# A change to a kernel

A Trainium2 kernel in raw Bass for eight cores. Each change is traced through the code before it is run; then its result is given, and at the end why.

## The inputs

From the reference program:

~~~python
kernel_name = 'mk_xattn_ffn_d4_seqx_r8_328d9b'
~~~

The reference program's inputs, by name, type and shape, before any split over the cores:

~~~text
x: float32 [32, 64, 128]
ctx_1024: float32 [32, 64, 128]
mask_BxS2_if0: int32 [32, 64]
L0_xattn_Wq: float32 [128, 128]
L0_xattn_bq: float32 [128]
L0_xattn_Wk: float32 [128, 128]
L0_xattn_bk: float32 [128]
L0_xattn_Wv: float32 [128, 128]
L0_xattn_bv: float32 [128]
L0_xattn_Wo: float32 [128, 128]
L0_xattn_bo: float32 [128]
L0_ffn_U1: float32 [128, 32]
L0_ffn_V1: float32 [32, 512]
L0_ffn_b1: float32 [512]
L0_ffn_U2: float32 [512, 32]
L0_ffn_V2: float32 [32, 128]
L0_ffn_b2: float32 [128]
L1_xattn_W_ih: float32 [512, 256]
L1_xattn_W_hh: float32 [512, 128]
L1_xattn_b_ih: float32 [512]
L1_xattn_b_hh: float32 [512]
L1_xattn_Wq: float32 [128, 128]
L1_xattn_Wout: float32 [128, 256]
L1_xattn_b_out: float32 [128]
L1_ffn_up: float32 [8, 256, 128]
L1_ffn_gate: float32 [8, 256, 128]
L1_ffn_down: float32 [8, 128, 256]
L1_ffn_router: float32 [8, 128]
L1_ffn_w_up_s: float32 [256, 128]
L1_ffn_w_gate_s: float32 [256, 128]
L1_ffn_w_down_s: float32 [128, 256]
L2_xattn_igate_kernel: float32 [384, 4]
L2_xattn_igate_bias: float32 [4]
L2_xattn_fgate_kernel: float32 [384, 4]
L2_xattn_fgate_bias: float32 [4]
L2_xattn_outnorm_scale: float32 [128]
L2_ffn_w1: float32 [512, 128]
L2_ffn_conv_w: float32 [512, 1, 3]
L2_ffn_conv_b: float32 [512]
L2_ffn_w2: float32 [128, 512]
L3_xattn_Wk: float32 [128, 128]
L3_xattn_bk: float32 [128]
L3_xattn_Wv: float32 [128, 128]
L3_xattn_bv: float32 [128]
L3_xattn_Wq: float32 [128, 128]
L3_xattn_bq: float32 [128]
L3_xattn_Woff: float32 [80, 128]
L3_xattn_boff: float32 [80]
L3_xattn_Wo: float32 [128, 128]
L3_xattn_bo: float32 [128]
L3_ffn_Wr: float32 [128, 8]
L3_ffn_rb: float32 [8]
L3_ffn_W1: float32 [8, 128, 256]
L3_ffn_W2: float32 [8, 256, 128]
L3_ffn_W3: float32 [8, 128, 256]
L3_ffn_Ws1: float32 [128, 256]
L3_ffn_Ws2: float32 [256, 128]
L3_ffn_Ws3: float32 [128, 256]
~~~

## The kernel

This version passes the check below. Parts that the changes do not touch are left out, as marked.

~~~python
import numpy as np
import concourse.bass as bass
import concourse.mybir as mybir
from concourse.bass_utils import run_bass_kernel_spmd
from contextlib import ExitStack
F32 = mybir.dt.float32
BF16 = mybir.dt.bfloat16
I32 = mybir.dt.int32
ALU = mybir.AluOpType
ACT = mybir.ActivationFunctionType
AX = mybir.AxisListType
NCORES = 8
B_ALL, T, D = 32, 64, 128
B = B_ALL // NCORES
TOK = B * T
LN_EPS, HEAD_EPS = 1e-5, 1e-6
GE = "sem-ge"
MAGIC = 1.5 * 2.0 ** 23
BIG = 1e30
SPLIT = T // 2
# ... lines 21 to 23 left out
NB = B * SPLIT
E, HID = 8, 256
KH = HID // 128
FF, RANK = 512, 32
FB = FF // 128
R, DR = 16, 8
GRP = T // 4
NH, DH = 4, 32
HEADS, HD, NK = 16, 8, 5
HH = HEADS // 2
PTS = HEADS * NK
PAIRS = B // 2
def spread(ap, axis, n):
    shape = list(ap.shape)
    return ap.unsqueeze(axis).broadcast_to(shape[:axis] + [n] + shape[axis:])
def cut(i, n):
    return slice(i * n, i * n + n)
# ... lines 41 to 62 left out
def build(nc, w, mask, out):
    ctx = ExitStack()
    with ctx:
        def sb(name, shape, dt=F32):
            return ctx.enter_context(nc.sbuf_tensor(name, shape, dt))
        def sem(name):
            return ctx.enter_context(nc.semaphore(name))
        ps = ctx.enter_context(nc.psum_tensor("ps", [128, 8, 512], F32))
        v, loaded = {}, {}
        tiles = {}
        for pack, parts in PACKS.items():
            tiles[pack] = sb("pack_" + pack, [128, sum(c for _, _, c in parts)])
            loaded[pack] = sem("loaded_" + pack)
# ... lines 76 to 80 left out
        mask_loaded = sem("mask_loaded")
        out_stored = sem("out_stored")
# ... lines 83 to 85 left out
        x = v["x"]
        x_bt = x.rearrange("p (b t) -> p b t", b=B)
        cT = v["cT"]
        ident = v["ident"]
# ... lines 90 to 98 stand in the diff
            counts["v"] += 1
            ins.then_inc(v_step, 1)
        def end(ins):
            return ins.wait_op(v_step, counts["v"], GE)
        def step(ins):
            begin(end(ins))
        def pstep(pool, ins):
            counts["p"] += 1
            ins.then_inc(p_step, 1)
            pool.wait_ge(p_step, counts["p"])
        LNB = 3
        ln_q, ln_r = sb("ln_q", [128, TOK]), sb("ln_r", [128, TOK])
# ... lines 111 to 120 stand in the diff
            yield h + 1
            nc.scalar.activation(ln_r[:, 0:cols], ps[:, LNB, 256:256 + cols], ACT.Sqrt, bias=eps[:, :]).wait_op(ln_var, n + 1, GE).then_inc(ln_std, 1)
        def ln_vector(dve, n, cols, dst):
            begin(nc.vector.reciprocal(ln_r[:, 0:cols], ln_r[:, 0:cols]).wait_op(ln_std, n + 1, GE))
            shape = list(dst.shape)
            c, r = ps[:, LNB, 0:cols], ln_r[:, 0:cols]
            if len(shape) == 3:
                c, r = [a.rearrange("p (a b) -> p a b", a=shape[1]) for a in (c, r)]
            end(nc.vector.tensor_tensor(dst, c, r, ALU.mult)).then_inc(ln_done, 1)
        def drain(work):
            for _ in work:
                pass
        HAT = NK * HH * T
# ... lines 134 to 153 left out
        STEPS = 4 * 4
# ... lines 155 to 162 left out
        (a1_proj_ready, a1_proj_copied, a1_scored, a1_vt_ready, a1_v_copied, a1_max_ready, a1_shifted, a1_exp_ready, a1_rcp_ready,
         a1_prob_ready, a1_turned, a1_pt_copied, a1_attended, a1_o_copied, a1_out_ready, a1_sum_ready) = [sem("a1_" + s) for s in (
             "proj_ready", "proj_copied", "scored", "vt_ready", "v_copied", "max_ready", "shifted", "exp_ready", "rcp_ready",
             "prob_ready", "turned", "pt_copied", "attended", "o_copied", "out_ready", "sum_ready")]
        v8_zeroed, a1_rest_ready, a1_rest_copied = sem("v8_zeroed"), sem("a1_rest_ready"), sem("a1_rest_copied")
        def a1_project_rows(bank, m, rows, t0, t1):
            src = xn if m == A1_Q else cT
# ... lines 170 to 247 left out
        def a1_values(dve, h):
            if h >= 1:
                dve.wait_ge(a1_attended, h)
            for r in range(2):
                half = slice(64 * r, 64 * r + 64)
                src = ps[half, A1_VT, 0:256].rearrange("p (g j d) -> p j g d", g=2, j=4)[:, :, :, 0:DR]
                dst = a1_v8[half, :, r, 0:DR].rearrange("p (j g) d -> p j g d", g=2)
                nc.vector.tensor_copy(dst, src).wait_op(a1_vt_ready, h + 1, GE).then_inc(a1_v_copied, 1)
# ... lines 256 to 258 left out
        def a1_add(dve, part):
            r = ROUNDS[part]
            y = ps[:, A1_OUT, 0:64 * len(r)].rearrange("p (h j x) -> p j h x", j=B, x=STEPS)
            xs = x.rearrange("p (j h x) -> p j h x", j=B, x=STEPS)[:, :, r.start:r.stop, :]
            dve.wait_ge(a1_out_ready, part + 1)
            for j in range(B):
                ins = nc.vector.scalar_tensor_tensor(xs[:, j], y[:, j], v["bo"], xs[:, j], ALU.add, ALU.add)
# ... lines 266 to 269 left out
            end(ins).then_inc(x_done, 1)
# ... lines 271 to 273 left out
        def a1_copy_probs(act, h):
            if h >= 1:
                act.wait_ge(a1_attended, h)
            nc.scalar.copy(a1_pt[:, :, :].rearrange("p a b -> p (a b)"), ps[:, A1_P, :]).wait_op(a1_turned, h + 1, GE).then_inc(a1_pt_copied, 1)
        def a1_copy_attended(act, h):
            act.wait_ge(a1_attended, h + 1)
            for g in range(4):
                for r in range(2):
                    src = ps[32 * r:32 * r + 32, A1_AV, :].rearrange("p (n k g t) -> p n k g t", n=8, k=4, g=4)[:, :, :, g, :]
                    dst = a1_o[32 * g:32 * g + 32, :, cut(h, 64)].rearrange("p k (n q t) -> p q n k t", q=2, t=4)[:, r, :, :, :]
                    nc.scalar.copy(dst, src).then_inc(a1_o_copied, 1)
        def a1_zero_gpsimd(pool):
            nc.gpsimd.memset(a1_v8[:, :, :, :], 0.0).then_inc(v8_zeroed, 1)
        def a1_normalise(engine, h):
            engine.tensor_tensor(a1_e[:, :, :], a1_e[:, :, :], spread(a1_rcp[:, :], 2, 64), ALU.mult).wait_op(a1_rcp_ready, h + 1, GE).then_inc(a1_prob_ready, 1)
        f2_p, f2_h, f2_q = early(TOK)[0:RANK], early(FB, TOK), early(TOK)[0:RANK]
        f2_p_ready, f2_p_copied, f2_h_ready, f2_gelu_ready, f2_q_ready, f2_q_copied, f2_out_ready = [sem("f2_" + s) for s in (
            "p_ready", "p_copied", "h_ready", "gelu_ready", "q_ready", "q_copied", "out_ready")]
        def f2_tensor(pe, at, part):
# ... lines 293 to 296 left out
            nc.tensor.matmul(ps[0:RANK, 7, 0:n].rearrange("p (b t) -> p b t", b=B), v["u1"], xn_bt[:, :, t0:t1], start=True,
                             stop=True).wait_op(ln_done, 2 * part + 2, GE).then_inc(f2_p_ready, 1)
# ... lines 299 to 311 left out
        def f2_vector(dve, at, part):
# ... lines 313 to 320 left out
            xs = x_bt[:, :, t0:t1]
            nc.vector.scalar_tensor_tensor(xs, ps[:, 3, 256:256 + n].rearrange("p (b t) -> p b t", b=B), v["b2"], xs, ALU.add,
                                           ALU.add).wait_op(f2_out_ready, part + 1, GE).then_inc(x_done, 1)
        def f2_scalar(act, at, part):
# ... lines 325 to 328 left out
            for k in range(FB):
                nc.scalar.activation(f2_h[:, k, 0:n], ps[:, 3 + k, 0:n], ACT.Gelu_apprx_tanh,
                                     bias=v["b1"][:, k:k + 1]).wait_op(f2_h_ready, FB * part + k + 1, GE).then_inc(f2_gelu_ready, 1)
        ROUND = 5
        FIRST_ROUND = (0, 2)
        def early_tensor(pe, part):
# ... lines 335 to 365 left out
            for which in (1, 2):
                yield at + 1
                pe.wait_ge(x_done, done(part, which))
# ... lines 369 to 450 left out
        (l_setup, l_scaled, l_pre_ready, l_pre_copied, l_gates_ready, l_tanh_ready, l_uv_ready, l_cell_ready, l_ct_ready, l_tc_ready, l_h_ready, l_scored, l_hp_ready,
         l_max_ready, l_exp_ready, l_pt_ready, l_sum_ready, l_rcp_ready, l_ctx_ready, l_y_ready, l_yt_ready, l_attn_ready, l_hp_copied, l_zeroed) = [sem("l_" + s) for s in (
             "setup", "scaled", "pre_ready", "pre_copied", "gates_ready", "tanh_ready", "uv_ready", "cell_ready", "ct_ready", "tc_ready", "h_ready", "scored", "hp_ready",
             "max_ready", "exp_ready", "pt_ready", "sum_ready", "rcp_ready", "ctx_ready", "y_ready", "yt_ready", "attn_ready", "hp_copied", "zeroed")]
        l_o_ready = sem("l_o_ready")
# ... lines 456 to 483 left out
        def l_pre_tensor(pe):
            have(pe, "lstm")
            nc.tensor.matmul(ps[:, SC, 0:TOK], v["l_wq"], cT, start=True, stop=True).then_inc(l_pre_ready, 1)
# ... lines 487 to 497 left out
            nc.tensor.matmul(ps[:, SC, L_TOTAL:L_TOTAL + 1], v["mean"], l_pone[:, :], start=True, stop=True)
        l_pone = sb("l_pone", [128, 1])
        def l_pre_vector(dve):
            nc.vector.memset(l_pone[:, :], 1.0).then_inc(l_zeroed, 1)
            nc.vector.tensor_scalar(l_cq[:, :], ps[:, SC, 0:TOK], 0.5, None, ALU.mult).wait_op(l_pre_ready, 1, GE).then_inc(l_pre_copied, 1)
# ... lines 503 to 516 left out
        def l_fill(count):
            for _ in range(count):
                nc.tensor.matmul(ps[:, SC, 128:128 + FILL], l_fill16[:, 0:128], l_fill16[:, 0:FILL], start=True, stop=True)
# ... lines 520 to 564 left out
        def l_step_vector(dve, t, meanwhile):
# ... lines 566 to 568 left out
            begin(nc.vector.transpose(l_ot[:, :], l_tt[:, 3, :]).wait_op(l_o_ready, t + 1, GE))
# ... lines 570 to 579 left out
            nc.vector.scalar_tensor_tensor(l_y[:, :], ctxt[t % 2], l_rcp[:, :], l_hp[:, :], ALU.mult, ALU.add).wait_op(l_ctx_ready, t + 1, GE).then_inc(l_y_ready, 1)
            nc.vector.transpose(l_yt[:, :], l_y[:, :]).wait_op(l_y_ready, t + 1, GE).then_inc(l_yt_ready, 1)
            meanwhile(3 * t + 2)
        def l_step_scalar(act, t, meanwhile):
# ... lines 584 to 587 left out
            nc.scalar.activation(l_p[:, :], score, ACT.Exp, bias=l_nmax[:, :], accum_out=l_sum[:, :]).wait_op(l_max_ready, t + 1, GE).then_inc(l_exp_ready, 1)
# ... lines 589 to 591 left out
        GATE_BANK, UP_BANK, MIX_OUT = (4, 5), 6, 7
# ... lines 593 to 601 left out
        (mx_routed, mx_weights, mx_turned, mx_wrow_ready, mx_spread, mx_xw_ready, mx_gate_ready, mx_up_ready, mx_tanh_ready, mx_product, mx_hid_ready,
         mx_down, mx_picked) = [sem("mx_" + s) for s in ("routed", "weights", "turned", "wrow_ready", "spread", "xw_ready", "gate_ready", "up_ready", "tanh_ready",
                                                         "product", "hid_ready", "down", "picked")]
        ROUTE = 4
        LN_MIX8 = ln_index(2, 0)
        ITEMS = [E] + list(range(E))
# ... lines 608 to 610 left out
        m_shifted, m_exp_ready = sem("m_shifted"), sem("m_exp_ready")
        def mx_picks_gpsimd(pool):
            pick3 = mx_pick[PICK_PARTS]
            pstep(pool, nc.gpsimd.tensor_copy(mx_ident[:, :], ident))
            nc.gpsimd.tensor_copy(mx_pick[1][:, :, :], spread(ident[0:E, 0:E], 2, 128)).then_inc(mx_picked, 1)
            rows = PICK_PARTS * E
            pstep(pool, nc.gpsimd.tensor_copy(pick3[:, :, :], spread(ident[0:rows, 0:E], 2, 128)))
            for part in range(1, PICK_PARTS):
                pstep(pool, nc.gpsimd.tensor_tensor(pick3[:, :, :], pick3[:, :, :], spread(ident[0:rows, cut(part, E)], 2, 128), ALU.add))
            nc.gpsimd.engine_nop().then_inc(mx_picked, 1)
        def mx_sizes(c, second):
            if second:
# ... lines 623 to 633 stand in the diff
            s = "2" if second else "1"
            have(pe, "moe" + s)
            pe.wait_ge(mx_picked, 2)
            nln = LN_MIX8 if second else ln_index(c, 0)
            pe.wait_ge(ln_done, nln + 1)
            for i in range(tiles_):
                mm = nc.tensor.matmul(ps[0:size, LNB, cut(i, E)], mx_xn[:, cut(i, size)], v["router" + s], start=True, stop=True)
            mm.then_inc(mx_routed, 1)
            def weight(kind, e, k):
                if e == E:
# ... lines 644 to 649 stand in the diff
                                          start=True, stop=True)
# ... lines 651 to 656 stand in the diff
                nc.tensor.matmul(ps[:, spread_bank[e % ahead], 0:cols], mx_pick[parts][:, e, :], mx_wrow[0:parts * E, 0:cols],
                                 start=True, stop=True).then_inc(mx_spread, 1)
            def down(i):
                e = ITEMS[i]
                for k in range(KH):
                    mm = nc.tensor.matmul(ps[:, MIX_OUT, 0:cols], weight("down", e, k), mx_hid[i % 2][:, cut(k, cols)],
                                          start=i == 0 and k == 0, stop=i == len(ITEMS) - 1 and k == KH - 1)
# ... lines 664 to 692 left out
                elif i >= 2:
                    down(i - 1)
            yield q + len(ITEMS) + 1
# ... lines 696 to 702 stand in the diff
            have(dve, "moe" + s)
            nln = LN_MIX8 if second else ln_index(c, 0)
            dve.wait_ge(ln_done, nln + 1)
            def weigh(i):
                e = ITEMS[i]
# ... lines 708 to 714 left out
            def product(i):
# ... lines 716 to 721 left out
                nc.vector.tensor_tensor(mx_hid[i % 2][:, 0:KH * cols], th, ps[:, up_bank[i % ahead], 0:KH * cols], ALU.mult).wait_op(mx_up_ready, 9 * n + i + 1, GE).then_inc(mx_hid_ready, 1)
# ... lines 723 to 733 left out
            nc.vector.tensor_copy(mx_wrow[0:parts * E, 0:cols], ps[0:parts * E, LNB, 64:64 + cols]).then_inc(mx_wrow_ready, 1)
# ... lines 735 to 746 left out
            xs = x_bt[:, :, r0:r1]
            nc.vector.tensor_tensor(xs, ps[:, MIX_OUT, 0:cols].rearrange("p (b t) -> p b t", b=B), xs, ALU.add).then_inc(x_done, 1)
        def mx_scalar(act, h, c, second):
# ... lines 750 to 752 left out
            for i in range(len(ITEMS)):
# ... lines 754 to 758 left out
                if i == 0 and second:
                    yield h + ROUTE - 2
                    nc.scalar.activation(m_l[0:size, :, 0:tiles_], m_l[0:size, :, 0:tiles_], ACT.Exp).wait_op(m_shifted, 1, GE).then_inc(m_exp_ready, 1)
# ... lines 762 to 767 left out
        def m4_route(h, dve, logits, tiles_, size, n):
# ... lines 769 to 771 left out
            end(first_best(dve, here(m_logits), m_best[0:size, 0:tiles_], mx_wtok[0:size, 0:tiles_, 0:E], here(m_cand), tiles_, size)).then_inc(mx_weights, 1)
            yield h
        def m8_route(h, dve, logits, tiles_, size, n):
# ... lines 775 to 786 left out
            end(nc.vector.tensor_tensor(l, l, spread(best, 1, 2), ALU.subtract)).then_inc(m_shifted, 1)
            yield h + ROUTE - 2
            begin(nc.vector.tensor_tensor(best, l[:, 0, :], l[:, 1, :], ALU.add).wait_op(m_exp_ready, 1, GE))
# ... lines 790 to 801 left out
            end(ins).then_inc(mx_weights, 1)
# ... lines 803 to 813 left out
        (l5_set, l5_gates, l5_gcopied, l5_abs, l5_logf_ready, l5_run, l5_gf, l5_rows, l5_nm_ready, l5_qk, l5_mb, l5_fmb, l5_log, l5_d, l5_c, l5_sums, l5_en_ready,
         l5_abs_ready, l5_h_ready) = [sem("l5_" + s) for s in ("set", "gates", "gcopied", "abs", "logf_ready", "run", "gf", "rows", "nm_ready", "qk", "mb", "fmb", "log",
                                                               "d", "c", "sums", "en_ready", "abs_ready", "h_ready")]
        gw = v["gw"].rearrange("p (k n) -> p k n", k=3)
        l5_pre = sem("l5_pre")
        def l5_setup_gpsimd(pool):
# ... lines 820 to 823 left out
            for i in range(PAIRS):
                nc.gpsimd.tensor_tensor(l5_k[:, i], spread(cT[:, cut(i, KEYS)], 1, NH), spread(v["heads"], 2, KEYS), ALU.mult).then_inc(l5_set, 1)
# ... lines 826 to 832 left out
        def l5_pre_vector(dve):
            have(dve, "mid")
            src = ps[:, 5, 0:PAIRS * 2 * NH].rearrange("p (i n) -> p i n", i=PAIRS)
            begin(nc.vector.tensor_tensor(l5_gpre[:, :, :], src, spread(v["gb"], 1, PAIRS), ALU.add).wait_op(l5_pre, 1, GE))
        SCORES = (2, 1, 1, 4)
        def l5_tensor(pe, h0, c):
            a0, a1 = RANGE_A[c]
            nq = 2 * (a1 - a0)
            pe.wait_ge(ln_done, ln_index(c, 1) + 1)
# ... lines 842 to 844 left out
            heads = iter([(i, h) for i in range(PAIRS) for h in range(NH)])
# ... lines 846 to 875 left out
            nc.tensor.matmul(ps[:, LNB, 0:PAIRS * nq].rearrange("p (b t) -> p b t", b=B), v["pick32"], fm_bt[:, :, a0:a1], start=True, stop=True).then_inc(l5_fmb, 1)
# ... lines 877 to 884 left out
        def l5_vector(dve, h0, c):
# ... lines 886 to 899 left out
            begin(nc.vector.tensor_tensor_scan(l5_nm[:, :], v["reset"], ps[0:NH, LNB, 0:TOK], -BIG, ALU.add, ALU.max).wait_op(l5_rows, c + 1, GE))
            step(nc.vector.tensor_tensor(l5_fm[:, :], ps[0:NH, LNB, TOK:2 * TOK], l5_nm[:, :], ALU.add))
            end(nc.vector.tensor_scalar(l5_nm[:, :], l5_nm[:, :], -1.0, None, ALU.mult)).then_inc(l5_nm_ready, 1)
            causal = v["causal"].rearrange("p (b t) -> p b t", b=2)[:, :, a0:a1]
            for i in range(PAIRS):
                e = l5_e[i][:, :, 0:nq]
                yield h0 + 4 + i
                begin(nc.vector.tensor_tensor(e, ps[:, 6 + i, 0:NH * nq].rearrange("p (h s) -> p h s", h=NH), spread(l5_g[:, i, :], 2, nq), ALU.add).wait_op(l5_mb, 2 * c + i + 1, GE))
                end(nc.vector.tensor_tensor(e.rearrange("p h (b t) -> p h b t", b=2), e.rearrange("p h (b t) -> p h b t", b=2), spread(causal, 1, NH), ALU.min)).then_inc(l5_log, 1)
# ... lines 909 to 920 left out
            end(nc.vector.tensor_tensor(l5_h[:, 0:cols], ps[:, 6, 0:cols], n, ALU.mult)).then_inc(l5_h_ready, 1)
        def l5_scalar(act, h0, c):
# ... lines 923 to 930 left out
            nc.scalar.activation(fa, fa, ACT.Ln, bias=1.0).wait_op(l5_abs, 3 * c + 2, GE).then_inc(l5_abs, 1)
# ... lines 932 to 935 left out
            nc.scalar.activation(l5_en[:, 0:cols], ps[:, LNB, 0:cols], ACT.Exp, scale=-1.0).wait_op(l5_fmb, c + 1, GE).then_inc(l5_en_ready, 1)
# ... lines 937 to 939 left out
        def l5_add_vector(dve, c):
            a0, a1 = RANGE_A[c]
            xs = x_bt[:, :, a0:a1]
            nc.vector.scalar_tensor_tensor(xs, hn[:, 0:B * (a1 - a0)].rearrange("p (b t) -> p b t", b=B), v["scale"], xs, ALU.mult, ALU.add).wait_op(ln_done, ln_index(c, 2) + 1, GE).then_inc(x_done, 1)
# ... lines 944 to 953 left out
        (b6_wstep, b6_wsum, b6_w_ready, b6_padded, b6_x_turned, b6_xq_ready, b6_xq_turned, b6_xqt_ready, b6_up, b6_u_ready, b6_mid, b6_conv, b6_tanh, b6_silu,
         b6_h_turned, b6_hq_ready, b6_hq_turned, b6_hqt_ready, b6_out) = [sem("b6_" + s) for s in (
# ... lines 956 to 968 left out
        def b6_weights(dve, at):
            begin(nc.vector.tensor_scalar(b6_mean[:, :], ps[:, 7, 500:502], 1.0 / (D * FF), 1e-5, ALU.mult, ALU.max).wait_op(b6_wsum, 1, GE))
            step(nc.vector.reciprocal(b6_wscale[:, :], b6_mean[:, :]))
            for k in range(2):
# ... lines 973 to 977 left out
                end(nc.vector.tensor_scalar(b6_w[k], b6_w[k], -1.0, b6_mean[:, k:k + 1], ALU.max, ALU.mult)).then_inc(b6_w_ready, 1)
        def quantise(c, turned, m, dst, src, size, groups, least, back):
            amax, scale, worth = [t[m][0:size, 0:groups] for t in (b6_amax, b6_scale, b6_back)]
            begin(nc.vector.tensor_reduce(amax, src, AX.X, ALU.max, apply_absolute_value=True).wait_op(turned, c + 1, GE))
# ... lines 982 to 991 left out
        def b6_tensor(pe, h, c):
# ... lines 993 to 995 left out
            pe.wait_ge(ln_done, ln_index(c, 3) + 1)
# ... lines 997 to 1025 left out
        def b6_vector(dve, h6, c):
# ... lines 1027 to 1030 left out
            src = ps[0:size, 4, 0:PAIRS * D].rearrange("p (i d) -> p i d", i=PAIRS)
            quantise(c, b6_x_turned, 0, b6_xq[0:size], src, size, PAIRS, 1e-5, 1.0).then_inc(b6_xq_ready, 1)
            for k in range(FB):
# ... lines 1034 to 1036 left out
                begin(nc.vector.scalar_tensor_tensor(y, b6_u[:, k, :, r0:r1], taps[:, k, 0:1], y, ALU.mult, ALU.add).wait_op(b6_mid, FB * c + k + 1, GE))
                end(nc.vector.scalar_tensor_tensor(y, b6_u[:, k, :, r0 + 2:r1 + 2], taps[:, k, 2:3], y, ALU.mult, ALU.add)).then_inc(b6_conv, 1)
# ... lines 1039 to 1044 left out
            xs = x_bt[:, :, r0:r1]
            nc.vector.tensor_tensor(xs, ps[:, 6, 0:NB].rearrange("p (b t) -> p b t", b=B), xs, ALU.add).wait_op(b6_out, c + 1, GE).then_inc(x_done, 1)
        def b6_scalar(act, h, c):
# ... lines 1048 to 1051 left out
            nc.scalar.copy(b6_xqt[:, 0:cols], ps[:, 5, 0:cols]).wait_op(b6_xq_turned, c + 1, GE).then_inc(b6_xqt_ready, 1)
            yield h + 2
            act.wait_ge(b6_padded, 1)
            for k in range(FB):
                nc.scalar.copy(b6_u[:, k, :, a0 + 1:a1 + 1], ps[:, 6 + k // 2, cut(k % 2, cols)].rearrange("p (b t) -> p b t", b=B)).wait_op(b6_up, FB * c + 2 * (k // 2) + 2, GE).then_inc(b6_u_ready, 1)
            yield h + 3
            for k in range(FB):
                nc.scalar.activation(b6_h[:, k, :].rearrange("p (b t) -> p b t", b=B), b6_u[:, k, :, r0 + 1:r1 + 1], ACT.Identity,
                                     scale=taps[:, k, 1:2], bias=v["cb"][:, k:k + 1]).wait_op(b6_u_ready, FB * c + k + 1, GE).then_inc(b6_mid, 1)
# ... lines 1061 to 1063 left out
            nc.scalar.copy(b6_hqt[:, :], ps[:, 5, :]).wait_op(b6_hq_turned, c + 1, GE).then_inc(b6_hqt_ready, 1)
        d7_xn = sb("d7_xn", [128, NB])
        d7_q = sb("d7_q", [128, NB])
# ... lines 1067 to 1069 left out
        d7_vb = sb("d7_vb", [128, B, 4, 2, 32])
# ... lines 1071 to 1073 left out
        d7_hat = [shared[:, cut(k, HAT)].rearrange("p (n m) -> p n m", m=T) for k in range(2)]
        d7_prod = shared[:, cut(2, HAT)].rearrange("p (n m) -> p n m", m=T)
        d7_at = [sb(f"d7_at{k}", [128, 4 * NB]) for k in range(2)]
        d7_ctx = sb("d7_ctx", [128, NB])
        d7_sc, d7_mx, d7_sum, d7_rcp = [[sb(f"d7_{k}{i}", [128, n]) for i in range(2)] for k, n in (("sc", NK * HH), ("mx", HH), ("sum", HH), ("rcp", HH))]
        (d7_kv, d7_kt_ready, d7_vr_ready, d7_kb_ready, d7_vb_ready, d7_len_ready, d7_qp, d7_q_ready, d7_off, d7_ix_ready, d7_scored, d7_first_hat, d7_share, d7_abs, d7_hat_ready, d7_prod_ready,
         d7_shift, d7_exp, d7_att, d7_w, d7_w_last, d7_summed, d7_at_copied, d7_attended, d7_ctx_copied, d7_out) = [sem("d7_" + s) for s in (
             "kv", "kt_ready", "vr_ready", "kb_ready", "vb_ready", "len_ready", "qp", "q_ready", "off", "ix_ready", "scored", "first_hat", "share", "abs", "hat_ready", "prod_ready",
# ... lines 1082 to 1087 stand in the diff
                yield at + 1 + b // 2
                for dup in range(2):
                    mm = nc.tensor.matmul(ps[64 * dup:64 * dup + 64, LNB, cut(b, D)], cT[:, cut(b, T)], v["v_w"], start=True, stop=True)
            mm.then_inc(d7_kv, 1)
        def d7_pre_vector(dve, at):
            nc.vector.tensor_scalar(d7_kt[:, :], ps[:, 4, 0:TOK], v["k_b"], None, ALU.add).wait_op(d7_kv, 1, GE).then_inc(d7_kt_ready, 1)
            yield at + 2
            nc.vector.tensor_tensor(d7_vr[:, :, :], ps[:, LNB, :].rearrange("p (b d) -> p b d", b=B), spread(v["v_b"], 1, B), ALU.add).wait_op(d7_kv, 2, GE).then_inc(d7_vr_ready, 1)
            begin(nc.vector.tensor_copy(d7_maskf[:, :], mask_rows[:, :]).wait_op(mask_loaded, 16, GE))
# ... lines 1097 to 1099 left out
        def d7_setup_gpsimd(pool):
            pool.wait_ge(d7_kt_ready, 1)
            for b in range(B):
                nc.gpsimd.tensor_tensor(d7_kb[:, b], spread(d7_kt[:, cut(b, T)], 1, 4), spread(v["kmask"], 2, T), ALU.mult).then_inc(d7_kb_ready, 1)
            pool.wait_ge(d7_vr_ready, 1)
            vmask = v["vmask"].rearrange("p (j h) -> p j h", j=2)
            for b in range(B):
                for jj in range(2):
# ... lines 1108 to 1124 stand in the diff
                pe.wait_ge(d7_at_copied, 2 * c + hh + 1)
                for b in range(B):
                    for jj in range(2):
# ... lines 1128 to 1135 stand in the diff
                    yield h + W_AT + 4 * hh + turn
                    if pr % 2 == 0:
                        if c == hh == 1 and pr == 2:
                            pe.wait_ge(d7_w_last, 1)
                        else:
# ... lines 1141 to 1147 stand in the diff
                    attend(hh)
            if c == 1:
# ... lines 1150 to 1156 stand in the diff
            return engine.tensor_tensor(d7_hat[hh][:, :, :].rearrange("p (k h) m -> p k h m", k=NK)[:, first:end, :, :], spread(points, 3, T),
                                        spread(spread(v["keys"], 1, HH), 1, end - first), ALU.subtract)
        def weigh_points(engine, hh, part):
            some = slice(HH // 2 * part, HH // 2 * part + HH // 2)
            hat = d7_hat[hh][:, :, :].rearrange("p (k h) m -> p k h m", k=NK)[:, :, some, :]
            return engine.tensor_tensor(hat, hat, spread(d7_sc[hh][:, :].rearrange("p (k h) -> p k h", k=NK)[:, :, some], 3, T), ALU.mult)
        def d7_vector(dve, h, c):
# ... lines 1164 to 1170 stand in the diff
            step(nc.vector.tensor_scalar(y, y, MAGIC, length, ALU.subtract, ALU.mult))
            step(nc.vector.tensor_tensor(r, ix, y, ALU.subtract))
            yield h + 2
# ... lines 1174 to 1178 left out
            end(nc.vector.tensor_scalar(ix, r, 0.5, None, ALU.mult)).then_inc(d7_ix_ready, 1)
            dve.wait_ge(d7_ix_ready, c + 1)
            if c == 1:
                dve.wait_ge(d7_summed, 1)
# ... lines 1183 to 1185 left out
                end(nc.vector.tensor_scalar(hat, hat, 1.0, 0.0, ALU.add, ALU.max)).then_inc(d7_first_hat, 1)
            def product(hh, g):
                q, (first, end) = 4 * c + 2 * hh + g, POINTS[g]
                some = slice(HH * first, HH * end)
                if g == 0:
                    dve.wait_ge(d7_scored, c + 1)
# ... lines 1192 to 1198 stand in the diff
                some = slice(HH * first, HH * end)
                begin(nc.vector.tensor_reduce(d7_sc[hh][:, some], d7_prod[:, some, :], AX.X, ALU.add).wait_op(d7_prod_ready, q + 1, GE))
            def shift(hh):
                sc = d7_sc[hh][:, :].rearrange("p (k h) -> p k h", k=NK)
                step(nc.vector.tensor_reduce(d7_mx[hh][:, :], d7_sc[hh][:, :].rearrange("p (k h) -> p h k", k=NK), AX.X, ALU.max))
                end(nc.vector.tensor_tensor(sc, sc, spread(d7_mx[hh][:, :], 1, NK), ALU.subtract)).then_inc(d7_shift, 1)
            def softmax(hh):
                u = 2 * c + hh
                sc = d7_sc[hh][:, :].rearrange("p (k h) -> p k h", k=NK)
                begin(nc.vector.tensor_reduce(d7_sum[hh][:, :], d7_sc[hh][:, :].rearrange("p (k h) -> p h k", k=NK), AX.X, ALU.add).wait_op(d7_exp, u + 1, GE))
                step(nc.vector.reciprocal(d7_rcp[hh][:, :], d7_sum[hh][:, :]))
                end(nc.vector.scalar_tensor_tensor(sc, sc, 0.5, spread(d7_rcp[hh][:, :], 1, NK), ALU.mult, ALU.mult)).then_inc(d7_att, 1)
# ... lines 1211 to 1225 left out
            if c == 1:
                dve.wait_ge(d7_att, 2 * c + 2)
                weigh_points(nc.vector, 1, 1).then_inc(d7_w_last, 1)
            yield h + W_AT + 9
# ... lines 1230 to 1239 stand in the diff
                    buffer = d7_hat[hh][:, HH * first:HH * end, :].rearrange("p a b -> p (a b)")
                    if q == 4:
                        continue
                    yield h + 4 + 4 * hh + 2 * g
                    act.wait_ge(d7_share, q + 1 - c)
                    nc.scalar.activation(buffer, buffer, ACT.Abs).then_inc(d7_abs, 1)
                    yield h + 5 + 4 * hh + 2 * g
                    nc.scalar.activation(buffer, buffer, ACT.Relu, scale=-1.0, bias=1.0).wait_op(d7_abs, q + 1 - c, GE).then_inc(d7_hat_ready, 1)
                if hh == 1:
                    for k in range(2):
                        yield h + 11 + 4 * k
                        nc.scalar.activation(d7_sc[k][:, :], d7_sc[k][:, :], ACT.Exp, scale=0.5 * HD ** -0.5).wait_op(d7_shift, 2 * c + k + 1, GE).then_inc(d7_exp, 1)
# ... lines 1252 to 1260 stand in the diff
                if c == 1:
                    pool.wait_ge(d7_summed, hh + 1)
                for g in range(1 if c == 1 and hh == 0 else 0, 2):
                    distances(nc.gpsimd, hh, g).then_inc(d7_share, 1)
            for hh in range(2):
                pool.wait_ge(d7_att, 2 * c + hh + 1)
                for part in range(1 if c == hh == 1 else 2):
                    weigh_points(nc.gpsimd, hh, part).then_inc(d7_w, 1)
# ... lines 1269 to 1278 stand in the diff
            for _ in range(units):
                SLOTS.append(next(s for s in range(SLOTS[-1] + 1, SLOTS[-1] + 4) if s % 3 in thirds))
        def later_tensor(pe, c):
            a0, a1, na = width(c, False)
            r0, r1, _ = width(c, True)
            def norm(stage, which, src, cols, *weights):
                yield AT[stage]
                if which == 2:
                    pe.wait_ge(l5_h_ready, c + 1)
                else:
                    pe.wait_ge(x_done, done(c, (3, 4, None, 5, 6)[which]))
                yield from ln_tensor(pe, AT[stage], ln_index(c, which), src, cols, *weights)
            yield from norm("norm4", 0, x_bt[:, :, a0:a1], na)
            yield AT["mix4"]
            yield from mx_tensor(pe, AT["mix4"], c, False)
            yield from norm("norm5", 1, x_bt[:, :, a0:a1], na)
            yield AT["lstm5"]
            yield from l5_tensor(pe, AT["lstm5"], c)
            yield from norm("heads5", 2, l5_h[:, 0:na], na, "headcentre", "headmean")
            yield from norm("norm6", 3, x_bt[:, :, a0:a1], na)
# ... lines 1299 to 1306 stand in the diff
                yield AT[stage] + 1
                ln_vector(dve, ln_index(c, which), cols, dst)
            yield 0
            dve.wait_ge(l_attn_ready, a1)
            xs = x_bt[:, :, a0:a1]
            nc.vector.tensor_tensor(xs, xs, l_attn[:, a0:a1, :].rearrange("p t b -> p b t"), ALU.add).then_inc(x_done, 1)
            yield from norm("norm4", 0, na, mx_xn[:, 0:na])
            yield from mx_vector(dve, AT["mix4"], c, False, m4_route)
            yield from norm("norm5", 1, na, l5_xn_bt[:, :, a0:a1])
            yield from l5_vector(dve, AT["lstm5"], c)
            yield from norm("heads5", 2, na, hn[:, 0:na])
            l5_add_vector(dve, c)
# ... lines 1319 to 1325 stand in the diff
            yield from mx_scalar(act, AT["mix4"], c, False)
            yield from ln_scalar(act, AT["norm5"], ln_index(c, 1), na, eps_ln)
            yield from l5_scalar(act, AT["lstm5"], c)
            yield from ln_scalar(act, AT["heads5"], ln_index(c, 2), na, eps_head)
# ... lines 1330 to 1339 stand in the diff
            ln_vector(dve, LN_MIX8, TOK, mx_xn[:, :])
            yield from mx_vector(dve, AT["route8"], 1, True, m8_route)
        def last_scalar(act):
            yield from ln_scalar(act, AT["norm8"], LN_MIX8, TOK, eps_ln)
            yield from mx_scalar(act, AT["route8"], 1, True)
# ... lines 1345 to 1360 left out
            yield from b6_weights(dve, PREPARE + 6)
        BESIDE = 3 * RANGE_A[0][1]
        def early_slot(unit):
# ... lines 1364 to 1369 stand in the diff
                    for unit in work:
                        yield slots(unit)
            whole = all_of()
            due = [next(whole)]
            def meanwhile(third):
                while due[0] <= third:
# ... lines 1376 to 1381 left out
        def _(sp):
# ... lines 1383 to 1394 left out
            sp.wait_ge(x_done, MIXED)
# ... lines 1396 to 1398 left out
        def _(pool):
# ... lines 1400 to 1410 left out
        def _(pe):
            have(pe, "first")
            drain(ln_tensor(pe, 0, 0, x, TOK))
            have(pe, "attn")
            a1_project(pe, A1_ORDER.index(A1_K))
            pe.wait_ge(ln_done, 1)
            a1_project(pe, A1_ORDER.index(A1_Q))
            drain(early_tensor(pe, 0))
# ... lines 1419 to 1421 left out
            pe.wait_ge(ln_done, 3)
            l_gates_x(0).then_inc(l_gates_ready, 1)
            rest, meanwhile, pending = in_thirds((early_tensor(pe, 1), early_slot), (prepare_tensor(pe), early_slot), (later_tensor(pe, 0), later_slot))
            for t in range(T):
                if t + 1 == RANGE_0[1][0]:
# ... lines 1427 to 1433 stand in the diff
            nc.vector.memset(eps_ln[:, :], LN_EPS).then_inc(consts_ready, 1)
            nc.vector.memset(eps_head[:, :], HEAD_EPS).then_inc(consts_ready, 1)
            ln_vector(dve, 0, TOK, xn[:, :])
            have(dve, "attn")
            for m in (A1_K, A1_Q):
                a1_copy_projected(dve, A1_ORDER.index(m))
            drain(early_vector(dve, 0))
            rest, meanwhile, _ = in_thirds((early_vector(dve, 1), early_slot), (prepare_vector(dve), early_slot), (later_vector(dve, 0), later_slot))
# ... lines 1442 to 1448 stand in the diff
            act.wait_ge(consts_ready, 2)
            drain(ln_scalar(act, 0, 0, TOK, eps_ln))
            drain(early_scalar(act, 0))
            rest, meanwhile, _ = in_thirds((early_scalar(act, 1), early_slot), (later_scalar(act, 0), later_slot))
# ... lines 1453 to 1459 stand in the diff
    head = np.kron(np.eye(NH, dtype=np.float32), np.ones((DH, DH), np.float32))
    tri = np.kron(np.eye(2, dtype=np.float32), np.triu(np.ones((T, T), np.float32)))
    rowmask = np.ones((2, 4, 32), np.float32)
# ... lines 1463 to 1491 left out
def laid_out(a):
    col = lambda n: a[n].reshape(-1, 128).T
# ... lines 1494 to 1545 left out
    at = 0
    for name, rows, columns in parts:
# ... lines 1548 to 1562 left out
    for core in range(NCORES):
# ... lines 1564 to 1575 left out
~~~

## The check

Each version is built for the chip and then run in the instruction-level simulator with its race detector on. The run must end, and the outputs must be finite and agree with the reference within bounds. A version can fail by a data race, a semaphore race, a deadlock, NaN or inf, wrong values, a read of memory that it has not written, or a refusal by the build. The simulator fills memory that was never written with NaN and refuses most reads of bytes that still belong to an earlier tile. The race detector takes semaphore waits and drains, with what follows from them, as order. Queue order serves between TensorE's matmuls and transposes, except in the row-tile case below; on another engine it does not order a compute instruction's write after an earlier compute instruction's read, whatever the distance. It also counts as data races, when nothing orders them, two engines on one PSUM bank and 32-partition quadrant, reads included; two matmuls from different row tiles of one tiling mode into one bank and quadrant; and two Pool instructions in which different Q7 cores both read or both write the same 16 partitions, the cores being counted from each operand's start partition. A wait on an engine's compute instruction covers its earlier compute instructions. Most reads of SBUF or PSUM bytes last written under another tensor's name are refused, padding included.

## Change 1, to the kernel above

~~~diff
--- before.py
+++ after.py
@@ -90,9 +90,9 @@
         eps_ln, eps_head = sb("eps_ln", [128, 1]), sb("eps_head", [128, 1])
         consts_ready = sem("consts_ready")
         x_done = sem("x_done")
-        MIXED = 4 + 5 * 2 + 1
+        MIXED = 4 + 4 * 2 + 1
         def done(c, stage):
-            return 2 * c + stage if stage < 3 else 4 + 5 * c + stage - 2
+            return 2 * c + stage if stage < 3 else 4 + 4 * c + stage - 2
         v_step, p_step = sem("v_step"), sem("p_step")
         counts = {"v": 0, "p": 0}
         def begin(ins):
@@ -111,10 +111,16 @@
         ln_centred, ln_squared, ln_var, ln_std, ln_done = [sem("ln_" + s) for s in ("centred", "squared", "var", "std", "done")]
         def ln_index(c, which):
             return 5 + 5 * c + which
-        def ln_tensor(pe, h, n, src, cols, centre="centre", mean="mean"):
+        def ln_tensor(pe, h, n, src, cols, centre="centre", mean="mean", alone=False):
             nc.tensor.matmul(ps[:, LNB, 0:cols], v[centre], src, start=True, stop=True).then_inc(ln_centred, 1)
             yield h + 1
+            if alone:
+                l_fill(1)
             nc.tensor.matmul(ps[:, LNB, 256:256 + cols], v[mean], ln_q[:, 0:cols], start=True, stop=True).wait_op(ln_squared, n + 1, GE).then_inc(ln_var, 1)
+            if alone:
+                l_fill(3)
+                pe.wait_ge(ln_std, n + 1)
+                l_fill(5)
         def ln_scalar(act, h, n, cols, eps):
             yield h
             nc.scalar.activation(ln_q[:, 0:cols], ps[:, LNB, 0:cols], ACT.Square).wait_op(ln_centred, n + 1, GE).then_inc(ln_squared, 1)
@@ -623,11 +629,11 @@
                 return PAIRS, NB, 2
             a0, a1 = RANGE_A[c]
             return PAIRS, 2 * (a1 - a0), c
-        def mx_banks(c):
-            return ((UP_BANK,), (LNB,)) if c == 0 else ((UP_BANK, 0), (LNB, 1))
+        def mx_banks(second):
+            return ((UP_BANK, 0), (LNB, 1)) if second else ((UP_BANK,), (LNB,))
         def mx_tensor(pe, h, c, second):
             tiles_, size, n = mx_sizes(c, second)
-            up_bank, spread_bank = mx_banks(c)
+            up_bank, spread_bank = mx_banks(second)
             ahead = len(up_bank)
             cols = tiles_ * size
             parts = PICK_PARTS if second else 1
@@ -644,6 +650,10 @@
                     return v[kind + s + "s"][:, cut(k, 128)]
                 return v[kind + s][:, HID * e + 128 * k:HID * e + 128 * k + 128]
             def turn():
+                if second and c == 1:
+                    l_fill(6)
+                    pe.wait_ge(m_shifted, 1)
+                    l_fill(4)
                 pe.wait_ge(mx_weights, n + 1)
                 for i in range(tiles_):
                     mm = nc.tensor.matmul(ps[0:parts * E, LNB, 64 + size * i:64 + size * i + size], mx_wtok[0:size, i, 0:parts * E], mx_ident[0:size, 0:size],
@@ -651,6 +661,8 @@
                 mm.then_inc(mx_turned, 1)
             def spread_weight(e):
                 if e == 0:
+                    if second and c == 1:
+                        l_fill(2)
                     pe.wait_ge(mx_wrow_ready, n + 1)
                 if e >= ahead:
                     pe.wait_ge(mx_xw_ready, 9 * n + 2 + e - ahead)
@@ -696,7 +708,7 @@
             down(len(ITEMS) - 1)
         def mx_vector(dve, h, c, second, route):
             tiles_, size, n = mx_sizes(c, second)
-            up_bank, spread_bank = mx_banks(c)
+            up_bank, spread_bank = mx_banks(second)
             ahead = len(up_bank)
             cols = tiles_ * size
             s = "2" if second else "1"
@@ -1082,6 +1094,8 @@
              "shift", "exp", "att", "w", "w_last", "summed", "at_copied", "attended", "ctx_copied", "out")]
         POINTS = [(0, 2), (2, NK)]
         W_AT = 13
+        D7_MISC, D7_Q, D7_OFF, D7_CTX, D7_OUT = 2, 0, 128, 256, 384
+        d7_added, d7_half = sem("d7_added"), sem("d7_half")
         def d7_pre_tensor(pe, at):
             nc.tensor.matmul(ps[:, 4, 0:TOK], v["k_w"], cT, start=True, stop=True).then_inc(d7_kv, 1)
             for b in range(B):
@@ -1108,17 +1122,24 @@
                     nc.gpsimd.tensor_tensor(d7_vb[:, b, :, jj, :].rearrange("p x (h d) -> p x h d", h=4), d7_vr[:, b, :].rearrange("p (x h d) -> p x h d", x=4, h=4),
                                             spread(spread(vmask[:, jj, :], 1, 4), 3, HD), ALU.mult).then_inc(d7_vb_ready, 1)
         def d7_tensor(pe, h, c):
-            nc.tensor.matmul(ps[:, LNB, 0:NB], v["q_w"], d7_xn[:, :], start=True, stop=True).wait_op(ln_done, ln_index(c, 4) + 1, GE).then_inc(d7_qp, 1)
+            if c == 0:
+                pe.wait_ge(l_y_ready, T)
+            nc.tensor.matmul(ps[:, D7_MISC, D7_Q:D7_Q + NB], v["q_w"], d7_xn[:, :], start=True, stop=True).wait_op(ln_done, ln_index(c, 4) + 1, GE).then_inc(d7_qp, 1)
             yield h + 1
-            nc.tensor.matmul(ps[:, LNB, 256:256 + PTS], d7_q[:, :], v["off_w"], start=True, stop=True).wait_op(d7_q_ready, c + 1, GE).then_inc(d7_off, 1)
+            nc.tensor.matmul(ps[:, D7_MISC, D7_OFF:D7_OFF + PTS], d7_q[:, :], v["off_w"], start=True, stop=True).wait_op(d7_q_ready, c + 1, GE).then_inc(d7_off, 1)
             pe.wait_ge(d7_kb_ready, B)
             for turn in range(B):
                 yield h + 1 + turn
-                for xx in range(4):
-                    b = (xx + turn) % B
+                if turn == 2:
+                    pe.wait_ge(d7_half, c + 1)
+                for n in range(4):
+                    xx = 2 * (n % 2) + turn // 2
+                    b = (n % 2 + n // 2 + 2 * (turn % 2)) % B
                     part = slice(32 * xx, 32 * xx + 32)
-                    mm = nc.tensor.matmul(ps[32 * b:32 * b + 32, 4 + xx, 0:4 * T], d7_q[part, cut(b, SPLIT)],
+                    mm = nc.tensor.matmul(ps[32 * b:32 * b + 32, xx // 2, cut(xx % 2, 4 * T)], d7_q[part, cut(b, SPLIT)],
                                           d7_kb[part, b, :, :].rearrange("p a b -> p (a b)"), start=True, stop=True)
+                if turn == 1:
+                    mm.then_inc(d7_half, 1)
             mm.then_inc(d7_scored, 1)
             pe.wait_ge(d7_vb_ready, 2 * B)
             def attend(hh):
@@ -1128,8 +1149,11 @@
                         for y in range(2):
                             xx = 2 * hh + y
                             col = NB * (2 * y + jj) + SPLIT * b
-                            mm = nc.tensor.matmul(ps[32 * xx:32 * xx + 32, 5, cut(b, SPLIT)], d7_vb[:, b, xx, jj, :], d7_at[hh][:, col:col + SPLIT], start=jj == 0, stop=jj == 1)
+                            mm = nc.tensor.matmul(ps[32 * xx:32 * xx + 32, D7_MISC, D7_CTX + SPLIT * b:D7_CTX + SPLIT * b + SPLIT], d7_vb[:, b, xx, jj, :], d7_at[hh][:, col:col + SPLIT], start=jj == 0, stop=jj == 1)
                 mm.then_inc(d7_attended, 1)
+            if c == 1:
+                pe.wait_ge(d7_att, 2 * c + 1)
+                l_fill(14)
             for hh in range(2):
                 u = 2 * c + hh
                 for turn, pr in enumerate((2, 3, 0, 1) if c == hh == 1 else range(4)):
@@ -1141,7 +1165,7 @@
                             pe.wait_ge(d7_w, min(2 * u + pr // 2 + 1, 7))
                     for k in range(NK):
                         at = HH * k + 2 * pr
-                        mm = nc.tensor.matmul(ps[:, 4 + 2 * hh, cut(pr, NB)], d7_hat[hh][:, at:at + 2, :].rearrange("p a b -> p (a b)"), ident, start=k == 0, stop=k == NK - 1)
+                        mm = nc.tensor.matmul(ps[:, hh, cut(pr, NB)], d7_hat[hh][:, at:at + 2, :].rearrange("p a b -> p (a b)"), ident, start=k == 0, stop=k == NK - 1)
                 mm.then_inc(d7_summed, 1)
                 if c == 0:
                     yield h + W_AT + 4 + 4 * hh
@@ -1150,7 +1174,7 @@
                 attend(0)
                 attend(1)
             yield h + W_AT + 9
-            nc.tensor.matmul(ps[:, 7, 0:NB], v["o_w"], d7_ctx[:, :], start=True, stop=True).wait_op(d7_ctx_copied, c + 1, GE).then_inc(d7_out, 1)
+            nc.tensor.matmul(ps[:, D7_MISC, D7_OUT:D7_OUT + NB], v["o_w"], d7_ctx[:, :], start=True, stop=True).wait_op(d7_ctx_copied, c + 1, GE).then_inc(d7_out, 1)
         def distances(engine, hh, g):
             first, end = POINTS[g]
             points = d7_ix[:, NK * HH * hh:NK * HH * hh + NK * HH].rearrange("p (h k) -> p k h", k=NK)[:, first:end, :]
@@ -1164,7 +1188,7 @@
             yield h + 1
             ix, y, r = d7_ix[:, :], d7_y[:, :], d7_r[:, :]
             length, inverse = d7_len[:, :], d7_linv[:, :]
-            begin(nc.vector.tensor_tensor(ix, ps[:, LNB, 256:256 + PTS], v["off_b"], ALU.add).wait_op(d7_off, c + 1, GE))
+            begin(nc.vector.tensor_tensor(ix, ps[:, D7_MISC, D7_OFF:D7_OFF + PTS], v["off_b"], ALU.add).wait_op(d7_off, c + 1, GE))
             step(nc.vector.tensor_tensor(ix, ix, v["ref"], ALU.add))
             step(nc.vector.tensor_scalar(ix, ix, v["loc"][:, c:c + 1], None, ALU.add))
             step(nc.vector.tensor_scalar(y, ix, inverse, MAGIC, ALU.mult, ALU.add))
@@ -1192,7 +1216,7 @@
                 ready, count = (d7_first_hat, 1) if q == 4 else (d7_hat_ready, q + 1 - c)
                 nc.vector.tensor_tensor(d7_prod[:, some, :].rearrange("p (k x h) m -> p k x (h m)", k=end - first, x=2),
                                         d7_hat[hh][:, some, :].rearrange("p (k x h) m -> p k x (h m)", k=end - first, x=2),
-                                        spread(ps[:, 4 + 2 * hh:6 + 2 * hh, 0:4 * T], 1, end - first),
+                                        spread(ps[:, hh, :].rearrange("p (x m) -> p x m", x=2), 1, end - first),
                                         ALU.mult).wait_op(ready, count, GE).then_inc(d7_prod_ready, 1)
             def total(hh, g):
                 q, (first, end) = 4 * c + 2 * hh + g, POINTS[g]
@@ -1230,10 +1254,10 @@
             dve.wait_ge(d7_out, c + 1)
             r0, r1 = RANGE_B[c]
             xs = x_bt[:, :, r0:r1]
-            nc.vector.scalar_tensor_tensor(xs, ps[:, 7, 0:NB].rearrange("p (b t) -> p b t", b=B), v["o_b"], xs, ALU.add, ALU.add).then_inc(x_done, 1)
+            nc.vector.scalar_tensor_tensor(xs, ps[:, D7_MISC, D7_OUT:D7_OUT + NB].rearrange("p (b t) -> p b t", b=B), v["o_b"], xs, ALU.add, ALU.add).then_inc(d7_added, 1)
         def d7_scalar(act, h, c):
             yield h
-            nc.scalar.activation(d7_q[:, :], ps[:, LNB, 0:NB], ACT.Identity, bias=v["q_b"]).wait_op(d7_qp, c + 1, GE).then_inc(d7_q_ready, 1)
+            nc.scalar.activation(d7_q[:, :], ps[:, D7_MISC, D7_Q:D7_Q + NB], ACT.Identity, bias=v["q_b"]).wait_op(d7_qp, c + 1, GE).then_inc(d7_q_ready, 1)
             for hh in range(2):
                 for g, (first, end) in enumerate(POINTS):
                     q = 4 * c + 2 * hh + g
@@ -1252,9 +1276,9 @@
             for hh in range(2):
                 u = 2 * c + hh
                 yield h + W_AT + 3 + 4 * hh
-                nc.scalar.copy(d7_at[hh][:, :], ps[:, 4 + 2 * hh, :]).wait_op(d7_summed, u + 1, GE).then_inc(d7_at_copied, 1)
+                nc.scalar.copy(d7_at[hh][:, :], ps[:, hh, :]).wait_op(d7_summed, u + 1, GE).then_inc(d7_at_copied, 1)
             yield h + W_AT + 8
-            nc.scalar.copy(d7_ctx[:, :], ps[:, 5, 0:NB]).wait_op(d7_attended, 2 * c + 2, GE).then_inc(d7_ctx_copied, 1)
+            nc.scalar.copy(d7_ctx[:, :], ps[:, D7_MISC, D7_CTX:D7_CTX + NB]).wait_op(d7_attended, 2 * c + 2, GE).then_inc(d7_ctx_copied, 1)
         def d7_gpsimd(pool, c):
             pool.wait_ge(d7_ix_ready, c + 1)
             for hh in range(2):
@@ -1269,10 +1293,10 @@
         def width(c, second):
             r0, r1 = (RANGE_B if second else RANGE_A)[c]
             return r0, r1, B * (r1 - r0)
-        ALL, WIDE = (0, 1, 2), (0, 2)
+        ALL, WIDE, LAST = (0, 1, 2), (0, 2), (2,)
         NORM, AT = 2, {}
         SLOTS = [0]
-        for stage, units, thirds in (("norm4", NORM, ALL), ("mix4", len(ITEMS) + 3, WIDE), ("norm5", NORM, ALL), ("lstm5", 8, ALL), ("heads5", NORM, ALL),
+        for stage, units, thirds in (("norm4", NORM, ALL), ("mix4", len(ITEMS) + 3, LAST), ("norm5", NORM, ALL), ("lstm5", 8, LAST), ("heads5", NORM, ALL),
                                      ("norm6", NORM, ALL), ("ffn6", 9, WIDE), ("norm7", NORM, ALL), ("attn7", W_AT + 10, ALL), ("norm8", NORM, ALL),
                                      ("route8", ROUTE, ALL), ("mix8", len(ITEMS) + 2, WIDE)):
             AT[stage] = len(SLOTS)
@@ -1299,8 +1323,6 @@
             yield AT["ffn6"]
             yield from b6_tensor(pe, AT["ffn6"], c)
             yield from norm("norm7", 4, x_bt[:, :, r0:r1], NB)
-            yield AT["attn7"]
-            yield from d7_tensor(pe, AT["attn7"], c)
         def later_vector(dve, c):
             a0, a1, na = width(c, False)
             def norm(stage, which, cols, dst):
@@ -1319,7 +1341,6 @@
             yield from norm("norm6", 3, na, b6_xn[:, 0:na])
             yield from b6_vector(dve, AT["ffn6"], c)
             yield from norm("norm7", 4, NB, d7_xn[:, :])
-            yield from d7_vector(dve, AT["attn7"], c)
         def later_scalar(act, c):
             _, _, na = width(c, False)
             yield from ln_scalar(act, AT["norm4"], ln_index(c, 0), na, eps_ln)
@@ -1330,10 +1351,14 @@
             yield from ln_scalar(act, AT["norm6"], ln_index(c, 3), na, eps_ln)
             yield from b6_scalar(act, AT["ffn6"], c)
             yield from ln_scalar(act, AT["norm7"], ln_index(c, 4), NB, eps_ln)
-            yield from d7_scalar(act, AT["attn7"], c)
+        def sampled_tensor(pe, c):
+            yield AT["attn7"]
+            yield from d7_tensor(pe, AT["attn7"], c)
         def last_tensor(pe):
-            pe.wait_ge(x_done, done(1, 7))
-            yield from ln_tensor(pe, AT["norm8"], LN_MIX8, x, TOK)
+            yield AT["norm8"]
+            pe.wait_ge(x_done, done(1, 6))
+            pe.wait_ge(d7_added, 2)
+            yield from ln_tensor(pe, AT["norm8"], LN_MIX8, x, TOK, alone=True)
             yield from mx_tensor(pe, AT["route8"], 1, True)
         def last_vector(dve):
             yield AT["norm8"] + 1
@@ -1364,6 +1389,16 @@
             return 3 * (unit // 2) + WIDE[unit % 2]
         def later_slot(unit):
             return SLOTS[unit] + BESIDE
+        def sampled_slot(unit):
+            return 5 * (unit - AT["attn7"]) + 1
+        def beside_slot(unit):
+            return 3 * unit
+        def side_by_side(*works):
+            heads = [(slots, work, next(work, None)) for work, slots in works]
+            while any(unit is not None for _, _, unit in heads):
+                k = min((n for n in range(len(heads)) if heads[n][2] is not None), key=lambda n: heads[n][0](heads[n][2]))
+                slots, work, _ = heads[k]
+                heads[k] = (slots, work, next(work, None))
         def in_thirds(*works):
             def all_of():
                 for work, slots in works:
@@ -1427,7 +1462,8 @@
                     pe.wait_ge(ln_done, 5)
                 l_step_tensor(pe, t, meanwhile, pending)
             drain(rest)
-            drain(later_tensor(pe, 1))
+            side_by_side((sampled_tensor(pe, 0), sampled_slot), (later_tensor(pe, 1), beside_slot))
+            drain(sampled_tensor(pe, 1))
             drain(last_tensor(pe))
         @block.vector
         def _(dve):
@@ -1442,7 +1478,8 @@
             for t in range(T):
                 l_step_vector(dve, t, meanwhile)
             drain(rest)
-            drain(later_vector(dve, 1))
+            side_by_side((d7_vector(dve, AT["attn7"], 0), sampled_slot), (later_vector(dve, 1), beside_slot))
+            drain(d7_vector(dve, AT["attn7"], 1))
             drain(last_vector(dve))
         @block.scalar
         def _(act):
@@ -1453,7 +1490,8 @@
             for t in range(T):
                 l_step_scalar(act, t, meanwhile)
             drain(rest)
-            drain(later_scalar(act, 1))
+            side_by_side((d7_scalar(act, AT["attn7"], 0), sampled_slot), (later_scalar(act, 1), beside_slot))
+            drain(d7_scalar(act, AT["attn7"], 1))
             drain(last_scalar(act))
 def constants():
     eye = np.eye(128, dtype=np.float32)
~~~

### Trace

1. Hunks in order.
- `MIXED` and `done` use 4 additions per range.
- `ln_tensor` gains `alone`, adding `l_fill` matmuls (bank SC) and an `ln_std` wait.
- `mx_banks(second)` keeps banks 0 and 1 for mix8 only.
- `turn` and `spread_weight` gain fills and an `m_shifted` wait.
- d7 moves from banks 3, 4-7 to 0, 1 and 2, with new semaphores `d7_added` and `d7_half`.
- The score loop gets a new order, and c=1 gains `l_fill(14)`.
- `mix4` and `lstm5` use third 2 only.
- d7 leaves the `later_*` streams. `side_by_side` merges d7 c=0 with later c=1 on PE, DVE and ACT, then d7 c=1 is drained.

2. Sizes: B = 32/8 = 4, PAIRS = 2, TOK = 256, NB = 128, T = 64, HAT = 2560.

3. Does the `x_done` count match? Four early additions come first. Each c then adds LSTM attention, mix4, l5 and b6: four, while d7 increments `d7_added`. `done(0,3..6)` = 5..8 and `done(1,3..6)` = 9..12. Mix8 is the 13th, and MIXED = 4+8+1 = 13. `last_tensor` waits for 12 and for `d7_added` 2. All additions are on DVE, and the 13th covers earlier ones. The counts agree.

4. Scores by hand, `xx = 2*(n%2)+turn//2`, `b = (n%2+n//2+2*(turn%2))%4`.
- Turn 0: (xx0,b0), (2,1), (0,1), (2,2).
- Turn 1: (0,2), (2,3), (0,3), (2,0).
- Turn 2: (1,0), (3,1), (1,1), (3,2).
- Turn 3: (1,2), (3,3), (1,3), (3,0).
All 16 pairs appear once. Row tiles 0 and 1 both write bank 0, quadrant b. Is that a row-tile collision? Turn 1's last matmul has `d7_half`, and turn 2 starts with `pe.wait_ge(d7_half, c + 1)`. MATMULs complete in program order, so that wait covers all eight. Within a half, xx0 and xx2 go to different banks. The wait separates them.

5. Layout: score xx sits in bank xx//2, columns 256*(xx%2) onward. The product reads `ps[:, hh, :]` as "p (x m)", x = 2, m = 256, so x = xx - 2hh. The other operands are [p, k, 2, 4*64]. The shapes and meaning match, with one PSUM input.

6. Bank 2 has Q 0:128, OFF 128:208, CTX 256:384 and OUT 384:512, all disjoint. Engine collisions:
- ACT reads Q after `d7_qp`; the offset matmul waits on `d7_q_ready`.
- DVE reads OFF after `d7_off`; attends follow `d7_at_copied`, which follows `d7_summed`, `d7_w` and `d7_att`, all after that read.
- ACT copies CTX after both attends; OUT waits on `d7_ctx_copied`.

7. Can the c=1 Q matmul hit bank 2 while DVE reads c=0's OUT? The Q matmul waits only for `ln_done` 15. AT by sums: norm4 1, mix4 3 (12 units), norm5 15, lstm5 17, heads5 25, norm6 27, ffn6 29, norm7 38, attn7 40. The DVE addition for c=0 is at unit h+22, key 5*22+1 = 111. DVE's norm7 of c=1 is at unit 39, key 117. DVE issues the addition first, and a wait on `ln_done` covers DVE's earlier instructions. Ordered, by a margin of 6.

8. Banks 0 and 1: sums for hh=0 overwrite bank 0 only after `d7_w`, hence after both hh=0 products. DVE may still read bank 1, a different bank. The c=1 scores follow the c=0 attends, which waited for both ACT copies. Mix8 uses 0 and 1 after `d7_added` 2. LSTM leftovers: `pe.wait_ge(l_y_ready, T)`; DVE increments it once per step, so T is the last PSUM context read. The `l_attn` writer is left out, but its visible inputs are `l_yt` in SBUF.

9. Do c=0 d7 and c=1 later work collide? Printed later code uses banks 3 to 7: mix 4/5, 6, 3, 7; l5 3, 5, 6, 7; b6 4 to 7. Bank 7's `down` group stays open across yields, and d7 no longer writes bank 7, so no start clears it. Mix4 with `second` false uses (6), (3), as c=0 did.

10. SBUF. `d7_xn` is rewritten by norm7 c=1 on DVE after `ln_std`, which follows ACT and the later PE `ln_var` matmul; c=0's Q matmul is earlier on PE (key 1). `d7_q` for c=1 waits `d7_qp` 2, after all c=0 score matmuls. x: c=0 adds RANGE_B[0], c=1 works on RANGE_A[1] and RANGE_B[1]; BESIDE and the halo in `b6_u` suggest 0:32 against 32:64, though the tuples are left out. The users of `shared` besides d7 are partly left out.

11. Deadlock through the merge? Every engine chooses by the same keys, 5(u-40)+1 and 3u, ties to the sampled stream. Dependencies stay inside one stream, plus DVE to PE for `x_done` and norms, so the key order is one common order. The first `next` on each stream runs nothing: PE yields AT, DVE yields h+1 and 0, ACT yields h. Pool takes d7 c=0 then c=1, though its block is left out.

12. `v_step`: can interleaving break a chain? `end` waits for the total `counts["v"]`, which now includes the other stream's earlier increments on the same queue. It can only wait for more. No race.

13. Slots with LAST: mix4 5,8..38; norm5 39,40; lstm5 41..62; heads5 63,64; norm6 65,66; ffn6 68..80; norm7 81,82. With BESIDE (99 if RANGE_A[0] ends at 33) that ends at 181, below 192. Every `next` finds a slot, since three candidates contain every residue. Third 2 was already in use by both stages.

14. Fills. `l_fill` writes bank SC with start; SC's number is left out. In d7 c=1 it follows `d7_att` 3. If SC is 2, no engine reads bank 2 then and CTX is not yet written; if 0, the products of hh=0 are done; bank 1 would meet DVE's product(1). No printed line sets SC to 1. In `ln_tensor` the fills follow `d7_added` 2. In `turn`, `m_shifted` is incremented by DVE before `mx_weights`, already awaited there, so no new cycle. `ln_std` follows the already issued `ln_var` matmul. `l_fill` is a closure called after definition.

15. Weighing: no printed line gives a fault. The riskiest access is c=1's Q matmul into bank 2 against c=0's OUT read, closed by DVE order 111 before 117 and the `ln_done` wait. The row-tile sharing is closed by `d7_half`. Left-out aliases of `shared` and the SC bank remain the doubt; a data race would be the failure there. The forecast is that the version passes.

Verdict before the run: it passes the check (chance of passing: 77 in 100).

### Result

The version passed the check. It also gave the right result on a Trainium2 chip.

## Why change 1 passed

A near version failed with a data race:

~~~text
PsumBankConflict: PSUM bank conflict (core 0): PE WRITE(ps) and the earlier PE WRITE(ps) both use PSUM bank 0, partitions 96-127, and nothing orders them: the earlier instruction is PE instruction #3588 and engine PE is only synchronized with PE instructions through #3586. PSUM collision: two Tensor Engine matmuls from different row tiles (stationary operands at SBUF partitions 32 and 0, tiling mode 32x32) write the same PSUM bank quadrant (partitions 96-127 and 96-127) without ordering. The PE array runs different row tiles of one tiling mode concurrently; on trn2 this is NRT error 1004 (PSUM_COLLISION) at 4 or more fp32 columns per matmul and silently wrong sums at 1-2 columns.
[cut]
~~~

From that version to this one:

~~~diff
--- before.py
+++ after.py
@@ -1096,5 +1096,5 @@
         W_AT = 13
         D7_MISC, D7_Q, D7_OFF, D7_CTX, D7_OUT = 2, 0, 128, 256, 384
-        d7_added = sem("d7_added")
+        d7_added, d7_half = sem("d7_added"), sem("d7_half")
         def d7_pre_tensor(pe, at):
             nc.tensor.matmul(ps[:, 4, 0:TOK], v["k_w"], cT, start=True, stop=True).then_inc(d7_kv, 1)
@@ -1131,9 +1131,14 @@
             for turn in range(B):
                 yield h + 1 + turn
-                for xx in range(4):
-                    b = (xx + turn) % B
+                if turn == 2:
+                    pe.wait_ge(d7_half, c + 1)
+                for n in range(4):
+                    xx = 2 * (n % 2) + turn // 2
+                    b = (n % 2 + n // 2 + 2 * (turn % 2)) % B
                     part = slice(32 * xx, 32 * xx + 32)
                     mm = nc.tensor.matmul(ps[32 * b:32 * b + 32, xx // 2, cut(xx % 2, 4 * T)], d7_q[part, cut(b, SPLIT)],
                                           d7_kb[part, b, :, :].rearrange("p a b -> p (a b)"), start=True, stop=True)
+                if turn == 1:
+                    mm.then_inc(d7_half, 1)
             mm.then_inc(d7_scored, 1)
             pe.wait_ge(d7_vb_ready, 2 * B)
~~~

The easiest break is the score loop. Packing four score blocks into two banks puts `xx` 0 and 1 in bank 0, and 2 and 3 in bank 1. Those are different row tiles, since `part` starts at `32 * xx`. The kernel before the change gave each `xx` its own bank, `4 + xx`.

The near version used `b = (xx + turn) % B` with no wait. Bank 0, partitions 96-127 means b = 3. It is written by xx 1 at turn 2 and by xx 0 at turn 3. The message's start partitions 32 and 0 fit that pair, so it is likely the one; the message does not name source lines. The same form would also hit b = 1 and b = 2 between adjacent turns. Why those were not reported is not shown.

Here turns 0 and 1 issue only xx 0 and 2, and turns 2 and 3 only xx 1 and 3. All 16 pairs still occur once. `mm.then_inc(d7_half, 1)` at turn 1 and `pe.wait_ge(d7_half, c + 1)` at turn 2 put the first eight matmuls before any that share their bank and quadrant.

The rule is in the message and in the Trainium skill's page "PSUM — Partial Sum Buffer": different row tiles of one tiling mode may not write one bank and quadrant unordered.

The trace in hindsight. Step 4 decided it: it listed all 16 pairs, asked about the shared row tiles and closed the question with the `d7_half` wait. Recounting gives the same numbers: MIXED 13, keys 111 and 117, and norm7's last slot 82, or 181 with 99 added.



Step 8 took the last PSUM context read from `ctxt`, whose definition is left out. The ranges of `x` in step 10 and the 99 in step 13 rest on lines not printed, and step 14 could only argue by cases over the bank `SC`. Step 10 also left the users of `shared` open. The run shows no race there in the simulator, and the chip gave the right result; the value of `SC` stays unknown.

To carry over. When matmuls from different row tiles are packed into fewer PSUM banks, list (row tile, bank, quadrant) for each in issue order. Check that a semaphore wait that covers the earlier one, or an explicit drain, stands between any two of one tiling mode that share bank and quadrant but not row tile.
